# A change to a kernel

A Trainium2 kernel in raw Bass. Each change is traced through the code before it is run; then its result is given, and at the end why.

## The inputs

From the reference program:

~~~python
kernel_name = 'mk_recurrent_d2_jaxref_r8_51aa2b'
~~~

The reference program's inputs, by name, type and shape:

~~~text
L0_attn_inputs: float32 [16, 512, 128]
L0_attn_Wq: float32 [1024, 128]
L0_attn_Wk: float32 [256, 128]
L0_attn_Wv: float32 [256, 128]
L0_attn_Wo: float32 [128, 1024]
L0_attn_q_norm_w: float32 [64]
L0_attn_k_norm_w: float32 [64]
L0_ffn_router_weight: float32 [16, 128]
L0_ffn_e_bias: float32 [16]
L0_ffn_gate_w: float32 [16, 64, 128]
L0_ffn_up_w: float32 [16, 64, 128]
L0_ffn_down_w: float32 [16, 128, 64]
L0_ffn_sh_gate_w: float32 [128, 128]
L0_ffn_sh_up_w: float32 [128, 128]
L0_ffn_sh_down_w: float32 [128, 128]
L1_attn_ln1_g: float32 [128]
L1_attn_ln1_b: float32 [128]
L1_attn_wq: float32 [128, 128]
L1_attn_bq: float32 [128]
L1_attn_wk: float32 [128, 128]
L1_attn_bk: float32 [128]
L1_attn_wv: float32 [128, 128]
L1_attn_bv: float32 [128]
L1_attn_wproj: float32 [128, 128]
L1_attn_bproj: float32 [128]
L1_attn_ln2_g: float32 [128]
L1_attn_ln2_b: float32 [128]
L1_attn_w1: float32 [128, 512]
L1_attn_b1: float32 [512]
L1_attn_w2: float32 [512, 128]
L1_attn_b2: float32 [128]
L1_ffn_w_gate: float32 [352, 128]
L1_ffn_w_up: float32 [352, 128]
L1_ffn_w_down: float32 [128, 352]
~~~

## The kernel

This version passes the check below. Parts that the changes do not touch are left out, as marked.

~~~python
import numpy as np
import concourse.bass as bass
from concourse import mybir
from contextlib import ExitStack
F = mybir.dt.float32
R = mybir.dt.float32r
I32 = mybir.dt.int32
ACT = mybir.ActivationFunctionType
ALU = mybir.AluOpType
AX = mybir.AxisListType
B, S, HID = 16, 512, 128
P = 128
NT = S // P
H, KV, DH = 16, 4, 64
REP = H // KV
GH = REP + 1
GW = (REP + 2) * DH
E, K, G, TG, IM = 16, 4, 4, 2, 64
EG = E // G
NCH = E * IM // P
SCALE = 2.5
NH, HD = 16, 8
WIN = 64
QUAD = 4
PAD = WIN // 4
SP_ = S + 2 * PAD
NBLK = S // WIN
NW = 8
QTRS = NW * QUAD
FF = 4 * HID
IF = 352
NQ = IF * NT
BLOCK = 16
FCH = [(0, 128), (128, 128), (256, 96)]
UNITS = H * NT
GU = REP * NT
BIG = 3.0e38
MASKED = -30000.0
BS, BT, BO, BL1 = (0, 1), (2, 3), 4, (5, 6, 7)
class Chain:
    def __init__(self, eng, sem):
        self.eng, self.sem, self.n = eng, sem, 0
    def put(self, ins):
        ins.then_inc(self.sem, 1)
        self.n += 1
    def wait(self):
        self.eng.wait_ge(self.sem, self.n)
    def link(self, ins):
        self.put(ins)
        self.wait()
def evac_on_act(u):
    return u % 5 != 4
def act_evacs(u):
    return sum(evac_on_act(v) for v in range(u + 1))
def dve_evacs(u):
    return u + 1 - act_evacs(u)
LEAD = 9
TAIL = LEAD + UNITS
PROJ = {2 + p: p for p in range(NT)}
PROJ |= {LEAD + GU * (g - 1) + 3 * (t + 1): NT * g + t for g in range(1, KV) for t in range(NT)}
SPLIT = {n + 2: p for n, p in PROJ.items()}
TURN = {n + 3: p for n, p in PROJ.items()}
CTXT = {LEAD + GU * (g + 1) + 8 + 2 * j: 2 * g + j for g in range(KV - 1) for j in range(2)}
CTXT |= {TAIL + 3: 2 * (KV - 1), TAIL + 4: 2 * KV - 1}
MOE = {TAIL + 2 + c: c for c in range(NCH + 1)}
SLOTS_A = TAIL + 2 + NCH + 1 + 2
def orders():
    s_uses, t_uses = [], []
    for n in range(SLOTS_A):
        if n == 1:
            t_uses.append(("xn", 0))
        if n == 2:
            t_uses.append(("logits", 0))
        if n in PROJ:
            s_uses.append(("proj", PROJ[n]))
        u = n - LEAD
        if 0 <= u < UNITS:
            s_uses.append(("unit", u))
        if 0 <= u - 1 < UNITS:
            t_uses.append(("unit", u - 1))
        if n in TURN:
            t_uses += [("queries", TURN[n]), ("keys", TURN[n])]
        if n == TAIL + 1:
            t_uses.append(("weights", 0))
        if n in CTXT:
            t_uses.append(("context", CTXT[n]))
        if n in MOE:
            s_uses += [("gate", MOE[n]), ("up", MOE[n])]
            if MOE[n] < NCH:
                t_uses.append(("expand", MOE[n]))
        if n == SLOTS_A - 2:
            t_uses.append(("routed", 0))
    return s_uses, t_uses
S_USES, T_USES = orders()
def s_bank(kind, i):
    return BS[S_USES.index((kind, i)) % 2]
def t_bank(kind, i):
    return BT[T_USES.index((kind, i)) % 2]
def wide(ap, n):
    shape = list(ap.shape)
    return ap.unsqueeze(len(shape)).broadcast_to(shape + [n])
def over(ap, n):
    return ap.unsqueeze(1).broadcast_to([ap.shape[0], n, ap.shape[1]])
def build(nc, x, wqkv, wo_t, q_w, k_w, rope_cos, rope_sin, router_t, e_bias, wg_t, wu_t, wd_t,
          sel_in, ident_in, wqp, bqp, wkp, bkp, wvp, bvp, wproj, bproj, ln1g, ln1b, ln2g, ln2b,
          w1, b1, w2, b2, w_gate, w_up, w_down, blend, out):
    ctx = ExitStack()
    def sb(name, shape, dt=F):
        return ctx.enter_context(nc.sbuf_tensor(name, shape, dt))
    with ctx:
        PS = ctx.enter_context(nc.psum_tensor("PS", [P, 8, 512], F))
        WQKV = sb("WQKV", [P, KV, GW]); WO = sb("WO", [P, 8, HID])
        COS = sb("COS", [P, NT, GH, DH]); SIN = sb("SIN", [P, NT, GH, DH])
        ROUT = sb("ROUT", [P, E]); EB = sb("EB", [P, E])
        WG = sb("WG", [P, NCH + 1, P]); WU = sb("WU", [P, NCH + 1, P]); WD = sb("WD", [P, NCH + 1, HID])
        SEL = sb("SEL", [2 * E, NCH, P], R)
        ID = sb("ID", [P, P]); IDR = sb("IDR", [P, P], R)
        WQP = sb("WQP", [P, QUAD, P]); BQP = sb("BQP", [P, QUAD]); WKP = sb("WKP", [P, QUAD, P])
        BKP = sb("BKP", [P, QUAD])
        WVP = sb("WVP", [P, P]); BVP = sb("BVP", [P, P]); WPR = sb("WPR", [P, HID]); BPR = sb("BPR", [P, HID])
        LG1 = sb("LG1", [P, 1]); LB1 = sb("LB1", [P, 1]); LG2 = sb("LG2", [P, 1]); LB2 = sb("LB2", [P, 1])
        W1 = sb("W1", [P, FF]); B1 = sb("B1", [P, 4]); W2 = sb("W2", [P, 4, HID]); B2 = sb("B2", [P, HID])
        BLEND = sb("BLEND", [P, NW, P])
        WFG = sb("WFG", [P, 2 * IF]); WFD = sb("WFD", [P, 3, HID])
        HALF = sb("HALF", [P, 8])
        X = sb("X", [P, NT, HID]); XN = sb("XN", [P, NT, HID]); XNT = sb("XNT", [P, S])
        ST = sb("ST", [P, 2, NT, 6]); MV = sb("MV", [P, 2, NT, 2]); RSTD = sb("RSTD", [P, 2, NT])
        SQ = sb("SQ", [P, 2, GH, DH]); SS = sb("SS", [P, 2, GH]); RS = sb("RS", [P, 2, GH])
        QS = sb("QS", [P, 2, (2 * GH + 1) * DH], R)
        QT = sb("QT", [P, 2, REP, S], R); KT = sb("KT", [P, 2, 2, S], R)
        VE = sb("VE", [P, 2, NT, DH + 1])
        NMX = sb("NMX", [P, UNITS]); REC = sb("REC", [P, H, NT])
        ATT = sb("ATT", [P, 4 * S + 2 * NT * REP * DH + 4 * GH * DH])
# ... lines 134 to 136 left out
        PR = ATT[:, rope:rope + 2 * S].rearrange("p (i s) -> p i s", s=S)
        PT = ATT[:, rope + 2 * S:rope + 4 * S].rearrange("p (i s) -> p i s", s=S)
        CTX = ATT[:, rope + 4 * S:].rearrange("p (i t n) -> p i t n", i=2, t=NT)
        CXT = sb("CXT", [P, 8, S])
        EZ = sb("EZ", [P, NT, E]); SC = sb("SC", [P, NT, E]); SB = sb("SB", [P, NT, E]); CW = EZ
        GA = sb("GA", [P, NT * G, 4]); GM = sb("GM", [P, NT * G, 3])
        GS = sb("GS", [P, NT, 8]); GR = sb("GR", [P, NT, 8]); TOP = sb("TOP", [P, NT, 8])
        MK = sb("MK", [P, NT, E]); MR = GA[:, :, :].rearrange("p (t g) k -> p t (g k)", t=NT)
        DEN = sb("DEN", [P, NT]); C2 = sb("C2", [P, NT, 2 * E], R); CTS = sb("CTS", [2 * E, S], R)
        SG = sb("SG", [P, 2, S]); HH = sb("HH", [P, 2, S])
        HC = ATT[:, 0:(NCH + 1) * S].rearrange("p (c s) -> p c s", s=S)
        GSIL = sb("GSIL", [P, NT, HID]); X1 = sb("X1", [P, NT, HID])
        X1B = sb("X1B", [P, NT, HID]); XN1 = sb("XN1", [P, NT, HID]); XL = sb("XL", [P, NT, HID])
        XLP = sb("XLP", [P, SP_]); QP = sb("QP", [P, QUAD, SP_]); KP = sb("KP", [P, QUAD, SP_])
        VB = [sb(f"VB{i}", [P, NBLK, 8, 18]) for i in range(2)]
        MX1 = sb("MX1", [P, 2, QUAD]); RC1 = sb("RC1", [P, 16])
        WATT = sb("WATT", [P, NW * P + 4 * WIN * QUAD])
        CE = WATT[:, 0:NW * P].rearrange("p (w n) -> p w n", w=NW)
        PX = WATT[:, NW * P:NW * P + 2 * QUAD * WIN].rearrange("p (i a k) -> p i a k", i=2, a=QUAD)
        PTS = WATT[:, NW * P + 2 * QUAD * WIN:].rearrange("p (i j q) -> p i j q", i=2, j=2)
# ... lines 157 to 159 left out
        GT = QP[:, :, PAD:PAD + S]
        TG1 = [WATT[:, NQ:NQ + S], XLP[:, PAD:PAD + S]]
        QA = WATT[:, 0:NQ].rearrange("p (t n) -> p t n", t=NT)
        QB = KP[:, :, PAD:PAD + IF]
        AM, QSC, QIV = (XL[:, i, 0:NQ // BLOCK].rearrange("p (t b) -> p t b", t=NT) for i in range(3))
        FHT = GT[:, 0:3, :]
        WRAW = ATT[:, 0:6 * P + IF]
        SELF = CXT[0:2 * E, 0:2, :].rearrange("p a (c n) -> p (a c) n", n=P)
        QW = CXT[:, 2, 0:2 * DH].rearrange("p (c d) -> p c d", c=2)
        KW = CXT[:, 3, 0:2 * DH].rearrange("p (c d) -> p c d", c=2)
# ... lines 170 to 183 left out
        sems = {n: ctx.enter_context(nc.semaphore(n)) for n in names}
# ... lines 185 to 206 left out
        QSTEPS = 5
        with nc.Block() as block:
# ... lines 209 to 250 left out
            def _(dv):
# ... lines 252 to 267 left out
                for k in range(3):
                    dv.wait_ge(s.w_psum, k + 1)
                    if k < 2:
                        dv.tensor_copy(WFG[:, k * IF:(k + 1) * IF], PS[:, k, 0:IF])
                    else:
                        for c, (a, n) in enumerate(FCH):
                            dv.tensor_copy(WFD[0:n, c, :], PS[0:n, 2, c * P:(c + 1) * P])
            @block.tensor
            def _(pe):
                pe.wait_ge(s.w_dve, 1)
                for k in range(2):
                    for c, (a, n) in enumerate(FCH):
                        last = pe.transpose(PS[:, k, a:a + n], WRAW[0:n, (3 * k + c) * P:(3 * k + c + 1) * P],
                                            ID[0:n, 0:n])
                    last.then_inc(s.w_psum, 1)
                for c, (a, n) in enumerate(FCH):
                    last = pe.transpose(PS[0:n, 2, c * P:(c + 1) * P], WRAW[:, 6 * P + a:6 * P + a + n], ID[:, :])
                last.then_inc(s.w_psum, 1)
        setup_sems = ("loaded", "w_ready", "w_psum", "w_dve", "w_pool")
        body_sems = [sems[n] for n in names if n not in setup_sems]
        def clear():
            for q in body_sems:
                nc.sync.sem_clear(q)
            nc.all_engine_barrier(sem_only=True)
        clear()
        def both(layer0, layer1):
            while layer0 is not None or layer1 is not None:
                if layer0 is not None and next(layer0, 1) == 1:
                    layer0 = None
                if layer1 is not None and next(layer1, 1) == 1:
                    layer1 = None
        def one_pass(b0, b1_):
            with nc.Block() as block:
                @block.sync
                def _(sp):
                    if b0 is not None:
                        sp.dma_start(X[:, :, :], x[b0, :, :].rearrange("(t p) h -> p t h", p=P))\
                            .then_inc(s.x_loaded, 16)
                    if b1_ is not None:
                        sp.wait_ge(s.out_ready, 1)
                        sp.dma_start(out[b1_, :, :].rearrange("(t p) h -> p t h", p=P), OUT[:, :, :])\
                            .then_inc(s.stored, 16)
                        sp.wait_ge(s.stored, 16)
                @block.gpsimd
                def _(pool):
                    ch = Chain(pool, s.pchain)
                    def rstd(dst, src, scale, eps):
                        ch.link(pool.tensor_scalar(dst, src, scale, eps, ALU.mult, ALU.add))
                        return pool.tensor_tensor(dst, dst, HALF[:, 0:dst.shape[1]], ALU.pow)
                    def layer0():
                        for n in range(SLOTS_A):
                            if n == 0:
# ... lines 320 to 333 left out
                            yield
                    def layer1():
                        def ln_rstd(k):
                            pool.wait_ge(s.ln_var1, k + 1)
                            if k >= 1:
                                pool.wait_ge(s.ln_done1, k)
                            rstd(RSTD[:, 1, :], MV[:, 1, :, 1], 1.0, 1e-5).then_inc(s.ln_rstd1, 1)
# ... lines 341 to 361 left out
                def _(act):
                    def layer0():
                        for n in range(SLOTS_A):
# ... lines 365 to 382 left out
                            if n in PROJ:
                                p = PROJ[n]
                                i = p % 2
                                bank = s_bank("proj", p)
                                act.wait_ge(s.proj_psum, p + 1)
                                if p >= 2:
# ... lines 389 to 394 left out
                                act.activation(VE[:, g % 2, p % NT, 0:DH], PS[:, bank, GH * DH:GW], ACT.Copy)\
                                    .then_inc(s.v_ready, 1)
                            u = n - LEAD
                            if 0 <= u < UNITS:
                                act.wait_ge(s.neg_max, u + 1)
                                if u >= 2:
                                    act.wait_ge(s.pt_psum, u - 1)
                                act.activation(PR[:, u % 2, :], PS[:, s_bank("unit", u), :], ACT.Exp,
                                               bias=NMX[:, u:u + 1]).then_inc(s.exp_done, 1)
                            v = u - 1
                            if 0 <= v < UNITS and evac_on_act(v):
                                act.wait_ge(s.pt_psum, v + 1)
                                if v >= 2:
                                    act.wait_ge(s.pv_psum, v - 1)
                                act.activation(PT[:, v % 2, :], PS[:, t_bank("unit", v), :], ACT.Copy)\
                                    .then_inc(s.pt_by_act, 1)
                            if n in TURN:
# ... lines 412 to 414 left out
                                if g >= 2:
                                    act.wait_ge(s.s_psum, GU * (g - 1))
                                act.activation(QT[:, g % 2, :, t * P:(t + 1) * P],
                                               PS[:, t_bank("queries", p), :].rearrange("p (h s) -> p h s", h=REP),
# ... lines 419 to 443 left out
                            yield
                    def layer1():
                        b0_, b1b, b2_ = BL1
                        yield
# ... lines 448 to 452 left out
                        for a in range(QUAD):
                            act.wait_ge(s.k1_psum, a + 1)
                            act.activation(KP[:, a, PAD:PAD + S], PS[:, b2_, :], ACT.Identity, bias=BKP[:, a:a + 1])\
                                .then_inc(s.k1_ready, 1)
                            yield
                        yield
                        yield
                        for q in range(QTRS + 2):
                            if q < QTRS:
                                act.wait_ge(s.s1_sub, q + 1)
                                act.activation(PX[:, q % 2, :, :], PX[:, q % 2, :, :], ACT.Exp).then_inc(s.p1_exp, 1)
                            v = q - 1
                            if 0 <= v < QTRS:
                                act.wait_ge(s.p1t_psum, v + 1)
                                if v >= 2:
                                    act.wait_ge(s.o1_psum, v - 1)
                                act.activation(PTS[:, v % 2, :, :],
                                               PS[:, BL1[v % 2], 0:2 * P].rearrange("p (j q) -> p j q", q=P),
                                               ACT.Copy).then_inc(s.p1t_ready, 1)
                            yield
                        act.wait_ge(s.ct1_psum, 1)
# ... lines 474 to 499 left out
                        for c, (a, n) in enumerate(FCH):
                            act.wait_ge(s.fht_psum, c + 1)
                            act.activation(FHT[0:n, c, :], PS[0:n, BL1[c], :], ACT.Copy).then_inc(s.fht_ready, 1)
                        yield
                        act.wait_ge(s.fd_psum, 1)
# ... lines 505 to 508 left out
                def _(dv):
                    ch = Chain(dv, s.dchain)
                    def stats(layer, src):
                        for t in range(NT):
                            ch.put(dv.bn_stats(ST[:, layer, t, :], src[:, t, :]))
                        ch.wait()
                        for t in range(NT):
                            last = dv.bn_aggr(MV[:, layer, t, :], ST[:, layer, t, :])
                        return last
                    def normed(layer, src, dst):
                        for t in range(NT):
                            last = dv.tensor_scalar(dst[:, t, :], src[:, t, :], MV[:, layer, t, 0:1],
                                                    RSTD[:, layer, t:t + 1], ALU.subtract, ALU.mult)
                        return last
                    def mark_top(vals, marked, keep):
                        for t in range(NT):
                            ch.put(dv.max(TOP[:, t, :], vals[:, t, :]))
                        ch.wait()
                        ch.link(dv.memset(TOP[:, :, keep:8], BIG))
                        for t in range(NT):
                            ch.put(dv.match_replace(marked[:, t, :], TOP[:, t, :], vals[:, t, :], -BIG))
                        ch.wait()
                    def routing():
# ... lines 532 to 556 left out
                        ch.link(dv.tensor_tensor(CW[:, :, :], SC[:, :, :], MR[:, :, :], ALU.mult))
                        ch.link(dv.tensor_reduce(DEN[:, :], CW[:, :, :], AX.X, ALU.add))
                        ch.link(dv.tensor_scalar(DEN[:, :], DEN[:, :], 1e-20, None, ALU.add))
                        ch.link(dv.reciprocal(DEN[:, :], DEN[:, :]))
                        ch.link(dv.tensor_scalar(DEN[:, :], DEN[:, :], SCALE, None, ALU.mult))
                        ch.link(dv.tensor_tensor(CW[:, :, :], CW[:, :, :], wide(DEN[:, :], E), ALU.mult))
                        ch.link(dv.tensor_copy(C2[:, :, 0:E], CW[:, :, :]))
# ... lines 564 to 566 left out
                    def layer0():
                        route = routing()
                        for n in range(SLOTS_A):
                            if n == 0:
                                dv.wait_ge(s.x_loaded, 16)
                                stats(0, X).then_inc(s.ln_var, 1)
                            if n == 1:
                                dv.wait_ge(s.ln_rstd, 1)
                                normed(0, X, XN).then_inc(s.ln_done, 1)
                            if n in SPLIT:
                                p = SPLIT[n]
                                i = p % 2
                                dv.wait_ge(s.hi_ready, p + 1)
                                qs = QS[:, i, 0:2 * GH * DH].rearrange("p (h c) -> p h c", h=GH)
                                dv.tensor_tensor(qs[:, :, DH:2 * DH], T1[:, i, :, :], qs[:, :, 0:DH].bitcast(F),
                                                 ALU.subtract).then_inc(s.lo_ready, 1)
                            if n in PROJ:
                                p = PROJ[n]
                                i, t = p % 2, p % NT
                                ps = PS[:, s_bank("proj", p), 0:GH * DH]
                                dv.wait_ge(s.v_ready, p + 1)
                                if p >= 2:
                                    dv.wait_ge(s.rstd_qk, p - 1)
                                dv.tensor_reduce(SS[:, i, :], SQ[:, i, :, :], AX.X, ALU.add).then_inc(s.sumsq, 1)
                                if p >= 2:
                                    dv.wait_ge(s.qn_ready, p - 1)
                                    dv.wait_ge(s.hi_ready, p - 1)
                                    dv.wait_ge(s.lo_ready, p - 1)
                                dv.tensor_tensor(T1[:, i, :, :], ps.rearrange("p (h d) -> p h d", d=DH),
                                                 COS[:, t, :, :], ALU.mult)
                                dv.tensor_tensor(T2[:, i, :, :].rearrange("p h (c d) -> p h c d", c=2),
                                                 ps.rearrange("p (h c d) -> p h c d", c=2, d=DH // 2)[:, :, ::-1, :],
                                                 SIN[:, t, :, :].rearrange("p h (c d) -> p h c d", c=2), ALU.mult)\
                                    .then_inc(s.rope_parts, 1)
                            u = n - LEAD
                            if 0 <= u < UNITS:
                                dv.wait_ge(s.s_psum, u + 1)
                                dv.tensor_reduce(NMX[:, u:u + 1], PS[:, s_bank("unit", u), :], AX.X, ALU.max,
                                                 negate=True).then_inc(s.neg_max, 1)
                            v = u - 1
                            if 0 <= v < UNITS and not evac_on_act(v):
                                dv.wait_ge(s.pt_psum, v + 1)
                                if v >= 2:
                                    dv.wait_ge(s.pv_psum, v - 1)
                                dv.tensor_copy(PT[:, v % 2, :], PS[:, t_bank("unit", v), :]).then_inc(s.pt_by_dve, 1)
                            if 0 <= u - 2 < UNITS and (u - 2) % NT == NT - 1:
                                h = (u - 2) // NT
                                g = h // REP
                                o = PS[:, BO, 0:NT * (DH + 1)].rearrange("p (t d) -> p t d", d=DH + 1)
                                dv.wait_ge(s.pv_psum, NT * (h + 1))
                                if g >= 2 and h % REP == 0:
                                    dv.wait_ge(s.ctxt_psum, 2 * (g - 1))
                                ch.link(dv.reciprocal(REC[:, h, :], o[:, :, DH]))
                                dv.tensor_tensor(CTX[:, g % 2, :, DH * (h % REP):DH * (h % REP + 1)], o[:, :, 0:DH],
                                                 wide(REC[:, h, :], DH), ALU.mult).then_inc(s.ctx_ready, 1)
                            if n >= LEAD + 4:
                                next(route, None)
                            if n in MOE:
                                c = MOE[n]
                                dv.wait_ge(s.silu_done, c + 1)
                                dv.wait_ge(s.up_psum, c + 1)
                                up = PS[:, s_bank("up", c), :]
                                if c < NCH:
                                    if c >= 2:
# ... lines 631 to 635 left out
                                    dv.tensor_tensor(HC[:, c, :], HH[:, c % 2, :], PS[:, t_bank("expand", c), :],
                                                     ALU.mult).then_inc(s.h_ready, 1)
                                else:
                                    dv.tensor_tensor(HC[:, c, :], SG[:, c % 2, :], up, ALU.mult)\
                                        .then_inc(s.h_ready, 1)
# ... lines 641 to 651 left out
                    def layer1():
# ... lines 653 to 663 left out
                        for a in range(QUAD):
                            dv.wait_ge(s.q1_psum, a + 1)
                            dv.tensor_scalar(QP[:, a, PAD:PAD + S], PS[:, b1b, :], BQP[:, a:a + 1], HD ** -0.5,
                                             ALU.add, ALU.mult).then_inc(s.q1_ready, 1)
                            yield
                        for par in range(2):
                            dv.wait_ge(s.v1_psum, par + 1)
                            for half in range(2):
                                rows = slice(WIN * half, WIN * half + WIN)
                                last = dv.tensor_tensor(
                                    VB[par][rows, :, :, 9 * half:9 * half + HD],
                                    PS[rows, BL1[par], :].rearrange("p (b j d) -> p b j d", b=NBLK, d=HD),
                                    BVP[rows, WIN * half:WIN * half + WIN].rearrange("p (j d) -> p j d", d=HD)
                                    .unsqueeze(1).broadcast_to([WIN, NBLK, 8, HD]), ALU.add)
                            last.then_inc(s.v1_ready, 1)
                            yield
                        for q in range(QTRS + 2):
                            w, i = q // QUAD, q % 2
                            if q < QTRS:
                                sc = PS[:, BL1[i], 0:QUAD * WIN].rearrange("p (a k) -> p a k", k=WIN)
                                mx = MX1[:, i, :]
                                dv.wait_ge(s.s1_psum, q + 1)
                                if w in (0, NW - 1):
                                    edge, rest = (slice(0, WIN), slice(WIN, P)) if w == 0 else \
                                        (slice(WIN, P), slice(0, WIN))
                                    keys = slice(PAD, WIN) if w == 0 else slice(0, WIN - PAD)
                                    ch.put(dv.tensor_reduce(mx[edge], sc[edge, :, keys], AX.X, ALU.max))
                                    ch.link(dv.tensor_reduce(mx[rest], sc[rest], AX.X, ALU.max))
                                else:
                                    ch.link(dv.tensor_reduce(mx, sc, AX.X, ALU.max))
                                if q >= 2:
                                    dv.wait_ge(s.p1t_psum, q - 1)
                                last = dv.tensor_tensor(PX[:, i, :, :], sc, wide(mx, WIN), ALU.subtract)
                                if w in (0, NW - 1):
                                    ch.link(last)
                                    pads = slice(0, PAD) if w == 0 else slice(WIN - PAD, WIN)
                                    last = dv.memset(PX[edge, i, :, pads], MASKED)
                                last.then_inc(s.s1_sub, 1)
                            v = q - 2
                            if v >= 0 and v % QUAD == QUAD - 1:
                                dv.wait_ge(s.o1_psum, v + 1)
                                o = PS[:, b2_, 0:8 * 18].rearrange("p (j d) -> p j d", d=9)
                                ch.link(dv.reciprocal(RC1[:, :], o[:, :, HD]))
                                dv.tensor_tensor(CE[:, v // QUAD, :].rearrange("p (j d) -> p j d", d=HD),
                                                 o[:, :, 0:HD], wide(RC1[:, :], HD), ALU.mult).then_inc(s.ce_ready, 1)
                            yield
                        yield
# ... lines 711 to 754 left out
                def _(pe):
                    def turn(bank, src):
                        for t in range(NT):
                            last = pe.transpose(PS[:, bank, t * P:(t + 1) * P], src[:, t, :], ID[:, :])
                        return last
# ... lines 760 to 780 left out
                    def take_s(kind, i):
                        at = S_USES.index((kind, i))
                        if at >= 2:
                            before, j = S_USES[at - 2]
                            if before == "unit":
                                pe.wait_ge(s.exp_done, j + 1)
                            else:
                                freed(before, j)
                        return BS[at % 2]
                    def copied(v):
                        if evac_on_act(v):
                            pe.wait_ge(s.pt_by_act, act_evacs(v))
                        else:
                            pe.wait_ge(s.pt_by_dve, dve_evacs(v))
                    def take_t(kind, i):
                        at = T_USES.index((kind, i))
                        if at >= 2:
                            before, j = T_USES[at - 2]
                            if before == "unit":
                                copied(j)
                            else:
                                freed(before, j)
                        return BT[at % 2]
                    def layer0():
                        for n in range(SLOTS_A):
# ... lines 806 to 808 left out
                            if n == 2:
                                pe.wait_ge(s.xt_ready, 1)
                                bank = take_t("logits", 0)
                                for t in range(NT):
                                    last = pe.matmul(PS[:, bank, t * E:(t + 1) * E], XNT[:, t * P:(t + 1) * P],
                                                     ROUT[:, :], start=True, stop=True)
                                last.then_inc(s.logit_psum, 1)
                            if n in PROJ:
# ... lines 817 to 819 left out
                                pe.matmul(PS[:, bank, 0:GW], XNT[:, t * P:(t + 1) * P], WQKV[:, g, :],
                                          start=True, stop=True).then_inc(s.proj_psum, 1)
                            u = n - LEAD
                            if 0 <= u < UNITS:
                                h, t = u // NT, u % NT
                                g = h // REP
                                if u % GU == 0:
                                    pe.wait_ge(s.queries_copied, NT * (g + 1))
                                    pe.wait_ge(s.keys_copied, NT * (g + 1))
                                bank = take_s("unit", u)
                                q = QT[:, g % 2, h % REP, t * P:(t + 1) * P]
                                pe.matmul(PS[:, bank, :], q, KT[:, g % 2, 0, :], start=True, stop=False)
                                pe.matmul(PS[:, bank, :], q, KT[:, g % 2, 1, :], start=False, stop=True)\
                                    .then_inc(s.s_psum, 1)
                            v = u - 1
                            if 0 <= v < UNITS:
                                pe.wait_ge(s.exp_done, v + 1)
                                bank = take_t("unit", v)
                                for k in range(NT):
                                    last = pe.transpose(PS[:, bank, k * P:(k + 1) * P],
                                                        PR[:, v % 2, k * P:(k + 1) * P], ID[:, :])
                                last.then_inc(s.pt_psum, 1)
                            if n in TURN:
# ... lines 843 to 850 left out
                                bank = take_t("keys", p)
                                for c in range(2):
                                    c0 = 2 * DH * REP + DH * c
                                    last = pe.transpose(PS[:, bank, c * P:(c + 1) * P].bitcast(R),
                                                        QS[:, i, c0:c0 + 2 * DH], IDR[:, :])
                                last.then_inc(s.keys_psum, 1)
                            v = u - 2
                            if 0 <= v < UNITS:
                                h, t = v // NT, v % NT
                                g = h // REP
                                copied(v)
                                if v % GU == 0:
                                    pe.wait_ge(s.v_ready, NT * (g + 1))
                                if t == 0 and h >= 1:
                                    pe.wait_ge(s.ctx_ready, h)
                                for k in range(NT):
# ... lines 867 to 877 left out
                            if n in CTXT:
# ... lines 879 to 882 left out
                                for t in range(NT):
                                    last = pe.transpose(PS[:, bank, t * P:(t + 1) * P],
                                                        CTX[:, g % 2, t, P * j:P * (j + 1)], ID[:, :])
                                last.then_inc(s.ctxt_psum, 1)
                            if n in MOE:
# ... lines 888 to 918 left out
                    def layer1():
# ... lines 920 to 925 left out
                        pe.wait_ge(s.xlp_ready, 1)
                        for a in range(QUAD):
                            if a >= 1:
                                pe.wait_ge(s.q1_ready, a)
                                pe.wait_ge(s.k1_ready, a)
                            pe.matmul(PS[:, b1b, :], WQP[:, a, :], XLP[:, PAD:PAD + S], start=True, stop=True)\
                                .then_inc(s.q1_psum, 1)
                            pe.matmul(PS[:, b2_, :], WKP[:, a, :], XLP[:, PAD:PAD + S], start=True, stop=True)\
                                .then_inc(s.k1_psum, 1)
                            yield
                        for par in range(2):
                            if par == 1:
                                pe.wait_ge(s.q1_ready, QUAD)
                            for bk in range(NBLK):
                                c0 = 2 * PAD * par + WIN * bk
                                for half in range(2):
                                    last = pe.matmul(PS[WIN * half:WIN * half + WIN, BL1[par], 64 * bk:64 * bk + 64],
                                                     XLP[:, c0:c0 + WIN], WVP[:, 64 * half:64 * half + 64],
                                                     start=True, stop=True)
                            last.then_inc(s.v1_psum, 1)
                            yield
                        for q in range(QTRS + 2):
                            v = q - 2
                            if v >= 0:
                                w, r = v // QUAD, v % QUAD
                                par, m = w // 4, w % 4
                                pe.wait_ge(s.p1t_ready, v + 1)
                                if r == 0 and w >= 1:
                                    pe.wait_ge(s.ce_ready, w)
                                if v == 0:
                                    pe.wait_ge(s.k1_ready, QUAD)
                                for bk in range(2):
                                    for a2 in range(2):
                                        j = 2 * r + a2
                                        last = pe.matmul(PS[WIN * bk:WIN * bk + WIN, b2_, 18 * j:18 * j + 18],
                                                         PTS[:, v % 2, a2, WIN * bk:WIN * bk + WIN],
                                                         VB[par][:, 2 * m + bk, j, :], start=True, stop=True)
                                last.then_inc(s.o1_psum, 1)
                            v = q - 1
                            if 0 <= v < QTRS:
                                pe.wait_ge(s.p1_exp, v + 1)
                                for a2 in range(2):
                                    last = pe.transpose(PS[:, BL1[v % 2], a2 * P:(a2 + 1) * P],
                                                        PX[:, v % 2, 2 * a2:2 * a2 + 2, :].rearrange("p a k -> p (a k)"),
                                                        ID[:, :])
                                last.then_inc(s.p1t_psum, 1)
                            if q < QTRS:
                                w, r = q // QUAD, q % QUAD
                                c0 = 2 * PAD * (w // 4) + P * (w % 4)
                                rows = slice(32 * r, 32 * r + HD)
                                if q == 0:
                                    pe.wait_ge(s.q1_ready, QUAD)
                                    pe.wait_ge(s.k1_ready, QUAD)
                                    pe.wait_ge(s.v1_ready, 2)
                                elif q >= 2:
                                    pe.wait_ge(s.p1t_ready, q - 1)
                                for a in range(QUAD):
                                    for bk in range(2):
                                        cols = slice(c0 + WIN * bk, c0 + WIN * bk + WIN)
                                        last = pe.matmul(PS[WIN * bk:WIN * bk + WIN, BL1[q % 2], a * WIN:(a + 1) * WIN],
                                                         QP[rows, a, cols], KP[rows, a, cols], start=True, stop=True)
                                last.then_inc(s.s1_psum, 1)
                            yield
                        pe.wait_ge(s.ce_ready, NW)
                        for w in range(NW):
                            t0 = P * (w % 4) - PAD + 2 * PAD * (w // 4)
                            a, z = max(t0, 0), min(t0 + P, S)
                            last = pe.matmul(PS[:, b0_, a:z], CE[:, w, :], BLEND[:, w, a - t0:z - t0],
                                             start=(w == 0), stop=(w == NW - 1), skip_group_check=True)
                        last.then_inc(s.ct1_psum, 1)
                        yield
                        pe.wait_ge(s.ct1_ready, 1)
                        for t in range(NT):
                            last = pe.matmul(PS[:, b1b, t * P:(t + 1) * P], CT1[:, t * P:(t + 1) * P], WPR[:, :],
                                             start=True, stop=True)
                        last.then_inc(s.out1_psum, 1)
                        yield
# ... lines 1003 to 1007 left out
                        for c in range(4):
                            if c == 3:
                                pe.wait_ge(s.gelu_done, 1)
                            pe.matmul(PS[:, BL1[c % 3], :], W1[:, c * P:(c + 1) * P], HT0[:, :], start=True, stop=True)\
                                .then_inc(s.ff1_psum, 1)
                        yield
# ... lines 1014 to 1094 left out
    half, r, a2, d = np.meshgrid(np.arange(2), np.arange(4), np.arange(2), np.arange(HD), indexing="ij")
# ... lines 1096 to 1118 left out
_ORDER = """x wqkv wo_t q_w k_w rope_cos rope_sin router_t e_bias wg_t wu_t wd_t sel_in ident_in wqp bqp wkp bkp
wvp bvp wproj bproj ln1g ln1b ln2g ln2b w1 b1 w2 b2 w_gate w_up w_down blend""".split()
def kernel(**inputs):
# ... lines 1122 to 1126 left out
    for name in _ORDER:
        a = np.ascontiguousarray(data[name])
        arrays[f"in_{name}"] = a
        args.append(nc.dram_tensor(f"in_{name}", a.shape, mybir.dt.from_np(a.dtype), kind="ExternalInput").ap())
    out = nc.dram_tensor("out_0", (B, S, HID), F, kind="ExternalOutput").ap()
# ... lines 1132 to 1135 left out
~~~

## The check

Each version is built for the chip and then run in the instruction-level simulator with its race detector on. The run must end, and the outputs must be finite and agree with the reference within bounds. A version can fail by a data race, a semaphore race, a deadlock, NaN or inf, wrong values, a read of memory that it has not written, or a refusal by the build. The simulator fills memory that was never written with NaN and refuses most reads of bytes that still belong to an earlier tile.

## Change 1, to the kernel above

~~~diff
--- before.py
+++ after.py
@@ -55,6 +55,7 @@
 def dve_evacs(u):
     return u + 1 - act_evacs(u)
 LEAD = 9
+LAG_T, LAG_O = 2, 3
 TAIL = LEAD + UNITS
 PROJ = {2 + p: p for p in range(NT)}
 PROJ |= {LEAD + GU * (g - 1) + 3 * (t + 1): NT * g + t for g in range(1, KV) for t in range(NT)}
@@ -76,8 +77,8 @@
         u = n - LEAD
         if 0 <= u < UNITS:
             s_uses.append(("unit", u))
-        if 0 <= u - 1 < UNITS:
-            t_uses.append(("unit", u - 1))
+        if 0 <= u - LAG_T < UNITS:
+            t_uses.append(("unit", u - LAG_T))
         if n in TURN:
             t_uses += [("queries", TURN[n]), ("keys", TURN[n])]
         if n == TAIL + 1:
@@ -96,6 +97,7 @@
     return BS[S_USES.index((kind, i)) % 2]
 def t_bank(kind, i):
     return BT[T_USES.index((kind, i)) % 2]
+MID, OVER = "mid", "over"
 def wide(ap, n):
     shape = list(ap.shape)
     return ap.unsqueeze(len(shape)).broadcast_to(shape + [n])
@@ -291,11 +293,13 @@
             nc.all_engine_barrier(sem_only=True)
         clear()
         def both(layer0, layer1):
-            while layer0 is not None or layer1 is not None:
-                if layer0 is not None and next(layer0, 1) == 1:
-                    layer0 = None
-                if layer1 is not None and next(layer1, 1) == 1:
-                    layer1 = None
+            running = [layer for layer in (layer0, layer1) if layer is not None]
+            while running:
+                said = [next(layer, OVER) for layer in running]
+                for i, layer in enumerate(running):
+                    if said[i] == MID:
+                        next(layer)
+                running = [layer for i, layer in enumerate(running) if said[i] != OVER]
         def one_pass(b0, b1_):
             with nc.Block() as block:
                 @block.sync
@@ -401,7 +405,7 @@
                                     act.wait_ge(s.pt_psum, u - 1)
                                 act.activation(PR[:, u % 2, :], PS[:, s_bank("unit", u), :], ACT.Exp,
                                                bias=NMX[:, u:u + 1]).then_inc(s.exp_done, 1)
-                            v = u - 1
+                            v = u - LAG_T
                             if 0 <= v < UNITS and evac_on_act(v):
                                 act.wait_ge(s.pt_psum, v + 1)
                                 if v >= 2:
@@ -573,6 +577,12 @@
                             if n == 1:
                                 dv.wait_ge(s.ln_rstd, 1)
                                 normed(0, X, XN).then_inc(s.ln_done, 1)
+                            u = n - LEAD
+                            if 0 <= u < UNITS:
+                                dv.wait_ge(s.s_psum, u + 1)
+                                dv.tensor_reduce(NMX[:, u:u + 1], PS[:, s_bank("unit", u), :], AX.X, ALU.max,
+                                                 negate=True).then_inc(s.neg_max, 1)
+                            yield MID
                             if n in SPLIT:
                                 p = SPLIT[n]
                                 i = p % 2
@@ -598,19 +608,15 @@
                                                  ps.rearrange("p (h c d) -> p h c d", c=2, d=DH // 2)[:, :, ::-1, :],
                                                  SIN[:, t, :, :].rearrange("p h (c d) -> p h c d", c=2), ALU.mult)\
                                     .then_inc(s.rope_parts, 1)
-                            u = n - LEAD
-                            if 0 <= u < UNITS:
-                                dv.wait_ge(s.s_psum, u + 1)
-                                dv.tensor_reduce(NMX[:, u:u + 1], PS[:, s_bank("unit", u), :], AX.X, ALU.max,
-                                                 negate=True).then_inc(s.neg_max, 1)
-                            v = u - 1
+                            v = u - LAG_T
                             if 0 <= v < UNITS and not evac_on_act(v):
                                 dv.wait_ge(s.pt_psum, v + 1)
                                 if v >= 2:
                                     dv.wait_ge(s.pv_psum, v - 1)
                                 dv.tensor_copy(PT[:, v % 2, :], PS[:, t_bank("unit", v), :]).then_inc(s.pt_by_dve, 1)
-                            if 0 <= u - 2 < UNITS and (u - 2) % NT == NT - 1:
-                                h = (u - 2) // NT
+                            v = u - LAG_O
+                            if 0 <= v < UNITS and v % NT == NT - 1:
+                                h = v // NT
                                 g = h // REP
                                 o = PS[:, BO, 0:NT * (DH + 1)].rearrange("p (t d) -> p t d", d=DH + 1)
                                 dv.wait_ge(s.pv_psum, NT * (h + 1))
@@ -699,6 +705,7 @@
                                     pads = slice(0, PAD) if w == 0 else slice(WIN - PAD, WIN)
                                     last = dv.memset(PX[edge, i, :, pads], MASKED)
                                 last.then_inc(s.s1_sub, 1)
+                            yield MID
                             v = q - 2
                             if v >= 0 and v % QUAD == QUAD - 1:
                                 dv.wait_ge(s.o1_psum, v + 1)
@@ -831,7 +838,8 @@
                                 pe.matmul(PS[:, bank, :], q, KT[:, g % 2, 0, :], start=True, stop=False)
                                 pe.matmul(PS[:, bank, :], q, KT[:, g % 2, 1, :], start=False, stop=True)\
                                     .then_inc(s.s_psum, 1)
-                            v = u - 1
+                            yield MID
+                            v = u - LAG_T
                             if 0 <= v < UNITS:
                                 pe.wait_ge(s.exp_done, v + 1)
                                 bank = take_t("unit", v)
@@ -854,7 +862,7 @@
                                     last = pe.transpose(PS[:, bank, c * P:(c + 1) * P].bitcast(R),
                                                         QS[:, i, c0:c0 + 2 * DH], IDR[:, :])
                                 last.then_inc(s.keys_psum, 1)
-                            v = u - 2
+                            v = u - LAG_O
                             if 0 <= v < UNITS:
                                 h, t = v // NT, v % NT
                                 g = h // REP
@@ -945,6 +953,31 @@
                             last.then_inc(s.v1_psum, 1)
                             yield
                         for q in range(QTRS + 2):
+                            if q < QTRS:
+                                w, r = q // QUAD, q % QUAD
+                                c0 = 2 * PAD * (w // 4) + P * (w % 4)
+                                rows = slice(32 * r, 32 * r + HD)
+                                if q == 0:
+                                    pe.wait_ge(s.q1_ready, QUAD)
+                                    pe.wait_ge(s.k1_ready, QUAD)
+                                    pe.wait_ge(s.v1_ready, 2)
+                                elif q >= 2:
+                                    pe.wait_ge(s.p1t_ready, q - 1)
+                                for a in range(QUAD):
+                                    for bk in range(2):
+                                        cols = slice(c0 + WIN * bk, c0 + WIN * bk + WIN)
+                                        last = pe.matmul(PS[WIN * bk:WIN * bk + WIN, BL1[q % 2], a * WIN:(a + 1) * WIN],
+                                                         QP[rows, a, cols], KP[rows, a, cols], start=True, stop=True)
+                                last.then_inc(s.s1_psum, 1)
+                            yield MID
+                            v = q - 1
+                            if 0 <= v < QTRS:
+                                pe.wait_ge(s.p1_exp, v + 1)
+                                for a2 in range(2):
+                                    last = pe.transpose(PS[:, BL1[v % 2], a2 * P:(a2 + 1) * P],
+                                                        PX[:, v % 2, 2 * a2:2 * a2 + 2, :].rearrange("p a k -> p (a k)"),
+                                                        ID[:, :])
+                                last.then_inc(s.p1t_psum, 1)
                             v = q - 2
                             if v >= 0:
                                 w, r = v // QUAD, v % QUAD
@@ -961,30 +994,6 @@
                                                          PTS[:, v % 2, a2, WIN * bk:WIN * bk + WIN],
                                                          VB[par][:, 2 * m + bk, j, :], start=True, stop=True)
                                 last.then_inc(s.o1_psum, 1)
-                            v = q - 1
-                            if 0 <= v < QTRS:
-                                pe.wait_ge(s.p1_exp, v + 1)
-                                for a2 in range(2):
-                                    last = pe.transpose(PS[:, BL1[v % 2], a2 * P:(a2 + 1) * P],
-                                                        PX[:, v % 2, 2 * a2:2 * a2 + 2, :].rearrange("p a k -> p (a k)"),
-                                                        ID[:, :])
-                                last.then_inc(s.p1t_psum, 1)
-                            if q < QTRS:
-                                w, r = q // QUAD, q % QUAD
-                                c0 = 2 * PAD * (w // 4) + P * (w % 4)
-                                rows = slice(32 * r, 32 * r + HD)
-                                if q == 0:
-                                    pe.wait_ge(s.q1_ready, QUAD)
-                                    pe.wait_ge(s.k1_ready, QUAD)
-                                    pe.wait_ge(s.v1_ready, 2)
-                                elif q >= 2:
-                                    pe.wait_ge(s.p1t_ready, q - 1)
-                                for a in range(QUAD):
-                                    for bk in range(2):
-                                        cols = slice(c0 + WIN * bk, c0 + WIN * bk + WIN)
-                                        last = pe.matmul(PS[WIN * bk:WIN * bk + WIN, BL1[q % 2], a * WIN:(a + 1) * WIN],
-                                                         QP[rows, a, cols], KP[rows, a, cols], start=True, stop=True)
-                                last.then_inc(s.s1_psum, 1)
                             yield
                         pe.wait_ge(s.ce_ready, NW)
                         for w in range(NW):
~~~

### Trace

1. The hunks, in order.
 - `LAG_T, LAG_O = 2, 3` are added. `orders()` appends `("unit", u - LAG_T)` to the T uses.
 - `MID, OVER` are added. `both` runs the first half of each layer, then the second half of any layer that yielded `MID`.
 - ACT: the PT evacuation moves to `u - LAG_T`.
 - DVE layer0: the `NMX` reduction moves ahead of SPLIT and PROJ, followed by `yield MID`. The PT copy uses lag 2 and CTX uses lag 3.
 - DVE layer1: `yield MID` comes between the `s1_sub` part and the `ce_ready` part.
 - PE layer0: `yield MID` follows the scores. Transposes use lag 2, PV uses lag 3.
 - PE layer1 window loop: scores q, `MID`, transposes q-1, PV q-2. This reverses the old order.

2. T bank order. In a slot PE issues unit u-2, then the turn, then context or MOE work. `orders()` appends in that order. At n = TAIL+1 the list has unit 63, then weights. At TAIL+2 it has expand 0, whose use two before is unit 63, so `copied(63)` is awaited. The producer and every `t_bank` reader use the same list. The numbering agrees.

3. Can the lag overwrite PR or PT? Exp u waits `pt_psum >= u-1`, so transpose u-2 has finished reading PR[u%2].
 - u=2 needs transpose 0, issued in PE slot u=2. u=40 needs transpose 38, and u=63 needs transpose 61, each issued in the same PE slot as its u.
 - PT copy v waits `pv_psum >= v-1`, which is PV v-2 done. For v=38 that is PV 36, issued in PE slot u=39, while the copy is in slot u=40.
 
 Data is safe. One new fact: ACT's exp in slot n now depends on the second PE half of slot n, where before it depended on slot n-1.

4. Do VE, CTX or HC get overwritten early? V for group g is first projected at u = 16(g-1)+3. The last PV of group g-2, unit 16(g-1)-1, is issued at u = 16(g-1)+2, before that projection on PE. `proj_psum` rises after it, since the Trainium skill's TensorE page says matmuls complete in program order. CTX for h=15 is written in slot TAIL+2 and is next transposed at TAIL+3. HC chunk 5, which overlaps PT, comes at TAIL+7 behind `up_psum`. These close.

5. The layer1 window loop. Scores q wait `p1t_ready >= q-1`, so the copy out of bank BL1[q%2] is done. For q=2 that is copy 0, on ACT in trip 1. Transposes q-1 wait `p1_exp >= q`, after the DVE subtraction has read the scores. PV 4w waits `ce_ready >= w`; for w=1, PV 4 is in trip 6 and CE 0 is written in trip 5. Last trip q=33: only PV 31 runs, then DVE reads it in its second half. Neither banks nor PX collide.

6. The generators. Each generator printed to its end of slot yields again after `MID`, so the bare `next(layer)` finds a yield. `u` survives as a local. DVE's chain counter follows emission order, and no put/wait pair spans a `MID`. That is sound; the end of DVE layer0 is left out.

7. Is the new interleaving free of cycles where layer1 has no `MID`? With both layers live, PE's queue in such a slot is: layer0 first half, all of layer1, layer0 second half. ACT has no `MID`: all of layer0, then all of layer1. So anything in PE's layer1 slot that needs ACT's layer1 in the same slot also needs ACT's layer0, which by step 3 needs PE's second half.

8. A search for such a wait. The QK projections wait `q1_ready >= a` and `k1_ready >= a`, from the previous trip: harmless. `ct1_ready` is awaited one slot after `ct1_psum`: harmless if aligned. The feed-forward is different:
 `for c in range(4):` / `if c == 3: pe.wait_ge(s.gelu_done, 1)` / `pe.matmul(PS[:, BL1[c % 3], :], ...)...then_inc(s.ff1_psum, 1)`, with no yield between.
 Chunk 3 reuses bank 5, so PE waits mid-slot for the GELU of chunk 0, which can only follow `ff1_psum` from chunk 0 of that same slot.

9. Which slot is it? The printed PE yields before it are 4 + 2 + 34 + 2 = 42, plus a few in the left-out lines 920 to 925 and 1003 to 1007. So n is in the forties or early fifties. Units run for n = 9..72, so layer0 is active. Taking n = 46, u = 37:
 - PE: scores 37; ff1 chunks 0, 1, 2; wait `gelu_done >= 1`; only then transpose 35.
 - ACT: layer0 exp 37 waits `pt_psum >= 36`, which is transpose 35; only then layer1's GELU.
 
 PE waits for ACT and ACT for PE. Even at a slot past 72, MOE work keeps layer0 in PE's second half.

10. Could something break this cycle? The GELU lines on ACT (within 474 to 499) are left out. If they sat in ACT slot n-1, they would precede exp 37 and the cycle would open. The printed counts speak for alignment: ACT has four k1 trips, two bare yields for the two V trips, 34 loop trips, and then `ct1_psum` in the slot where PE produces it. A GELU in slot n was legal before, because PE issued all of layer0, transposes included, ahead of ff1. A slot later than n would have hung even then, as chunk 3 would hold up the transposes that ACT awaits in slot n+1. Slot n is the natural reading, though not a proven one.

11. Similar exposure: DVE layer1 waits on Pool layer norm results would cycle if taken in one slot, with Pool's layer0 waiting for DVE's second half. Those lines are left out and cannot be settled.

12. Weighing. Buffer, bank and count checks close. The fault found is the circular wait at `gelu_done` in the first pass where both layers run; it does not depend on timing, only on the GELU sharing the ff1 slot. The forecast is a deadlock.

Verdict before the run: it deadlocks (chance of passing: 24 in 100).

### Result

The version deadlocked.

~~~text
DeadlockException: Deadlock detected!
simulate(): machine quiescent with 11 timeline(s) still parked — deadlock:
  Core 0: PE waits for ACT, ACT waits for PE.
  The program has branches, so an instruction said to be still to come may never run.
  Core 0: PE is stuck at I-6238 (Matmult, kernel.py:1020): gelu_done (Sem179) is 0 and must be >= 1. ACT I-3801 (Activation, kernel.py:487) would add 1, but comes 4 instructions after I-3796, where ACT is stuck; 7 more instructions would add to it.
  Core 0: ACT is stuck at I-3796 (Activation, kernel.py:406): pt_psum (Sem130) is 35 and must be >= 36. PE I-5094 (Matmult, kernel.py:847) adds 1 on each pass of its loop, and PE is stuck in that loop at I-6238; 63 more instructions would add to it.
  Core 0: DVE is stuck at I-4673 (TensorReduce, kernel.py:583): s_psum (Sem127) is 38 and must be >= 39. PE I-5051 (Matmult, kernel.py:839) adds 1 on each pass of its loop, and PE is stuck in that loop at I-6238; 63 more instructions would add to it.
  Core 0: SP is stuck at I-8453 (FusedRegOps, just before kernel.py:312): out_ready (Sem194) is 0 and must be >= 1. DVE I-4843 (TensorTensor, kernel.py:757) would add 1, but comes 102 instructions after I-4673, where DVE is stuck; 1 more instruction would add to it.
  Core 0: PL is stuck at I-3235 (EventSemaphore, just before kernel.py:319): sumsq (Sem117) is 13 and mus
~~~

## Trying a fix

Step 9 found it: PE's `gelu_done` wait (0, needs 1) precedes transpose 35, while ACT's exp 37 needs `pt_psum` 36 and has 35. `both` advances unsplit layer1 slots before layer0's second half. Mending `both` covers every such slot.

~~~diff
--- before.py
+++ after.py
@@ -295,10 +295,18 @@
         def both(layer0, layer1):
             running = [layer for layer in (layer0, layer1) if layer is not None]
+            halved = []
             while running:
-                said = [next(layer, OVER) for layer in running]
-                for i, layer in enumerate(running):
-                    if said[i] == MID:
-                        next(layer)
-                running = [layer for i, layer in enumerate(running) if said[i] != OVER]
+                late = [layer for layer in running[1:] if layer not in halved]
+                early = [layer for layer in running if layer not in late]
+                halved, kept = [], []
+                for group in (early, late):
+                    said = [(layer, next(layer, OVER)) for layer in group]
+                    for layer, word in said:
+                        if word == MID:
+                            next(layer)
+                            halved.append(layer)
+                        if word != OVER:
+                            kept.append(layer)
+                running = kept
         def one_pass(b0, b1_):
             with nc.Block() as block:
~~~

Layer1 now starts early only after a slot that yielded `MID`, so ff1 follows transpose 35. Window trips 1 to 33 stay interleaved; trip 0 runs late. The slot after the window still starts early, but PE there needs only `ce_ready` from the previous slot, and DVE's is a bare yield. Risks are a left-out slot, or a fault later in the loop that this hang hid; the restored order makes both unlikely. Chance of passing: 88 in 100.

The patched version passed the check.

The run confirms that the circular wait is gone; the patched version was not run on a chip. The patch cures the fault. It gives up the split around window trip 0 and layer1's early start in most slots outside the windows, a wider change than `gelu_done` alone required. "covers every such slot" is too wide: the unsplit PE slot after the windows still goes before layer0's second half, harmlessly, since CE 7 comes a slot earlier.

## Why change 1 failed

The rule comes from the code and the message: in PE's queue, a wait must not precede the PE work that ACT needs to reach the increment that the wait counts. The original `both` kept it by emitting all of layer0's slot before layer1's.

A chip run was not made, but the circular waits are in the program, and the Trainium skill's hang page names unsatisfiable waits as a cause, so a chip would hang too.

The trace in hindsight. The forecast of a deadlock was right. Steps 7 to 9 decided it, and the example n = 46, u = 37 proves to be the exact slot.

Step 4 has a slip that changes nothing. The transpose at TAIL+3 takes the columns of heads 12 and 13; those of h=15 are transposed at TAIL+4, still after they are written.

Step 10 rested on left-out ACT lines and was argued from yield counts; I-3801, 4 instructions after I-3796, settles it in favour of the same slot.

The layer-norm doubt of step 11 stays open for the failing version beyond n = 46, which the run did not reach. In the patched version that exposure is absent wherever the previous layer1 slot on that engine did not yield `MID`, since layer0's second half again comes before layer1's part there.

To carry over. When part of one stream's slot is moved behind another stream's slot on the same engine, look in the overtaking code for a wait on another engine inside that slot, and check whether that engine, or one that it waits for, must first pass a wait on the moved part.
